# A change to a kernel

A Trainium2 kernel in raw Bass. Each change is traced through the code before it is run; then its result is given, and at the end why.

## The inputs

From the reference program:

~~~python
kernel_name = 'mk_dlrm_tower_d1_rec_r8_9e22c7'
~~~

The reference program's inputs, by name, type and shape:

~~~text
dense_ctx: float32 [2048, 16]
ids: int32 [2048, 40]
tbl_0: float32 [1250, 32]
tbl_1: float32 [1250, 32]
tbl_2: float32 [12500, 32]
tbl_3: float32 [1250, 32]
tbl_4: float32 [1250, 32]
tbl_5: float32 [12500, 32]
tbl_6: float32 [1000, 32]
tbl_7: float32 [12500, 32]
tbl_8: float32 [1250, 32]
tbl_9: float32 [12500, 32]
tbl_10: float32 [1250, 32]
tbl_11: float32 [125000, 32]
tbl_12: float32 [12500, 32]
tbl_13: float32 [125000, 32]
tbl_14: float32 [1250, 32]
tbl_15: float32 [12500, 32]
tbl_16: float32 [125000, 32]
tbl_17: float32 [125000, 32]
tbl_18: float32 [12500, 32]
tbl_19: float32 [125000, 32]
tbl_20: float32 [1250, 32]
tbl_21: float32 [1250, 32]
tbl_22: float32 [12500, 32]
tbl_23: float32 [1000, 32]
tbl_24: float32 [12500, 32]
tbl_25: float32 [125000, 32]
tbl_26: float32 [1000, 32]
tbl_27: float32 [12500, 32]
tbl_28: float32 [1250, 32]
tbl_29: float32 [12500, 32]
tbl_30: float32 [1000, 32]
tbl_31: float32 [1250, 32]
tbl_32: float32 [1000, 32]
tbl_33: float32 [12500, 32]
tbl_34: float32 [1000, 32]
tbl_35: float32 [1000, 32]
tbl_36: float32 [1250, 32]
tbl_37: float32 [12500, 32]
tbl_38: float32 [1250, 32]
tbl_39: float32 [1000, 32]
W_top1: float32 [796, 512]
b_top1: float32 [512]
W_top2: float32 [512, 256]
b_top2: float32 [256]
W_top3: float32 [256, 1]
L0_rec_W: float32 [780, 32, 32]
~~~

## The kernel

This version passes the check below.

~~~python
from contextlib import ExitStack
import concourse.bass as bass
from concourse import mybir
F32 = mybir.dt.float32
F32R = mybir.dt.float32r
I32 = mybir.dt.int32
ALU = mybir.AluOpType
ACT = mybir.ActivationFunctionType
P = 128
BATCH, FIELDS, EMB = 2048, 40, 32
DENSE = 16
H1, H2 = 512, 256
TILES = BATCH // P
CHUNK = 2 * P
CHUNKS = BATCH // CHUNK
O1, O2 = H1 // P, H2 // P
BLOCK, SMALL = 16, 8
HOT = (6, 23, 26, 30)
HOTS = len(HOT)
ORDER = [f for f in range(FIELDS) if f not in HOT] + list(HOT)
GATHERED = FIELDS - HOTS
GROUP = 8
GROUPS = 5
A1, A2, B1, B2, S1 = range(GROUPS)
GROUP_SIZE = [GROUP, GROUP, GROUP, GROUP, SMALL - HOTS]
RAWS, ETS = 6, 3
QUARTER = 4
V_A, V_B, V_S, V_ROW = 0, 24, 48, 60
VOCAB, PART = 1000, 125
PARTS = VOCAB // PART
PAIRS = HOTS // 2
HOT_RING = 3
SLOTS = 25
PIECES, A_BANKS = 2 * SLOTS, 3
CLASSES = 7
CLASS_OF = [s // 4 for s in range(24)] + [6]
CLASS_END = [3, 7, 11, 15, 19, 23, 24]
ROWS = [120, 128, 120, 128, 128, 128, 112]
BUF_OF = [0, 1, 0, 1, 0, 1, 2]
OWN, CROSS = (0, 2), (1, 3, 4, 5)
HALVED = (1, 4)
HALF = EMB // 2
Z_BANKS = 2
def sources_of_slot(s):
    k, at = CLASS_OF[s], s % 4
    if k in OWN:
        base = 0 if k == 0 else BLOCK
        n = 8 if at < 2 else 7
        return [(base + 4 * at + u, 256 * u, [base + (4 * at + u + 1 + i) % BLOCK for i in range(n)]) for u in range(4)]
    if k in CROSS:
        first = {1: BLOCK, 3: BLOCK + GROUP, 4: 2 * BLOCK, 5: 2 * BLOCK}[k] + 2 * at
        base = BLOCK if k == 5 else 0
        return [(first + u, 512 * u, [base + i for i in range(BLOCK)]) for u in range(2)]
    out = []
    for j in range(SMALL):
        n = 4 if j < 4 else 3
        out.append((2 * BLOCK + j, 128 * j if j < 4 else 512 + 96 * (j - 4),
                    [2 * BLOCK + (j + 1 + i) % SMALL for i in range(n)]))
    return out
def k_base(s):
    k, at = CLASS_OF[s], s % 4
    if k in OWN and at > 1:
        return 64 + 28 * (at - 2)
    return 0 if k == 6 else 32 * at
SOURCES = [sources_of_slot(s) for s in range(SLOTS)]
W_WIDTH = [sum(EMB * len(x[2]) for x in SOURCES[s]) for s in range(SLOTS)]
W_AT = [sum(W_WIDTH[:s]) for s in range(SLOTS + 1)]
assert len({frozenset((j, i)) for x in SOURCES for j, _, met in x for i in met}) == FIELDS * (FIELDS - 1) // 2
assert W_AT[SLOTS] == FIELDS * (FIELDS - 1) // 2 * EMB
HI_AT = [-9, -7, -2, 2, 8]
T_AT = [-8, -6, -1, 3, 9]
COPY_AT = [-7, -5, 0, 4, 10]
V_AT = [-5, -4, -1, 3, 11]
V_LAST = [4, 4, 5, 5, 6]
ET_FROM = [0, 2, 4, 10, 16]
ET_LAST = [9 - SLOTS, 15 - SLOTS, 24 - SLOTS, 1, 3]
HOT_AT = [[-23 + 3 * k for k in range(PARTS)], [1 + 2 * k for k in range(PARTS)]]
HOT_COPY_AT = [0, 16]
HOT_FIRST = [[9 * p + k for k in range(PARTS)] for p in range(PAIRS)]
HOT_FIRST_COPY_AT = [8, 17]
HOT_FROM = [18, 19]
HOT_V_AT = 18
HOT_V_COPY_AT = [19, SLOTS + 1]
SUM_AT = [[end + 2 + i for i in range(4)] for end in CLASS_END[:6]] + [[29]]
Z_COPY_AT = [9, 13, 17, 21, 25, 29, 30]
R_AT = [[16, 17], [18, 19], [20, 21], [22, 23], [26, 27], [30, 31], [32, 33]]
R_FIRST = [[26, 26], [27, 27], [28, 28], [29, 29], [30, 30], [31, 31], [32, 33]]
R_RELU_AT = 34
T2_AT = [35, 36]
T2_RELU_AT = 37
T3_AT, Y_AT = 38, 39
DENSE_AT = 12
W_AHEAD = 14
STAGE = 6
FIRST = -W_AHEAD - 2
END = TILES * SLOTS
LAST = END + Y_AT - SLOTS + 1
def groups_at(n, at):
    return [(t, g) for g in range(GROUPS) for t in [(n - at[g]) // SLOTS]
            if (n - at[g]) % SLOTS == 0 and 0 <= t < TILES]
def tile_at(n, at):
    t, rest = divmod(n - at, SLOTS)
    return t if rest == 0 and 0 <= t < TILES else None
def hot_at(n):
    out = []
    for p in range(PAIRS):
        for k in range(PARTS):
            c, rest = divmod(n - HOT_AT[p][k], 2 * SLOTS)
            if rest == 0 and 0 < c < CHUNKS:
                out.append((c, p, k))
            if n == HOT_FIRST[p][k]:
                out.append((0, p, k))
    return out
def hot_copies_at(n):
    out = [(0, p) for p in range(PAIRS) if n == HOT_FIRST_COPY_AT[p]]
    for p in range(PAIRS):
        c, rest = divmod(n - HOT_COPY_AT[p], 2 * SLOTS)
        if rest == 0 and 0 < c < CHUNKS:
            out.append((c, p))
    return out
def chunk_at(n, at):
    c, rest = divmod(n - at, 2 * SLOTS)
    return c if rest == 0 and 0 <= c < CHUNKS else None
def sums_at(n):
    out = []
    for k in range(CLASSES):
        count = 8 if k == 6 else HALF if k in HALVED else EMB
        for i, at in enumerate(SUM_AT[k]):
            if (t := tile_at(n, at)) is not None:
                out.append((t, k, range(count * i // len(SUM_AT[k]), count * (i + 1) // len(SUM_AT[k])), count))
    return out
def rows_gathered(q):
    return 16 * sum(GROUP_SIZE[r % GROUPS] for r in range(q % RAWS, q + 1, RAWS))
HELD_BEFORE = [4 - CLASSES, 5 - CLASSES, 0, 1, 2, 3, 6 - CLASSES]
def build(nc, ids, ids_hot, tables, w, dense, w1, b1, w2, b2, w3, ident, pick, rows, out):
    with ExitStack() as ctx:
        def sb(name, shape, dt=F32):
            return ctx.enter_context(nc.sbuf_tensor(name, shape, dt))
        def psum(name, shape):
            return ctx.enter_context(nc.psum_tensor(name, shape, F32))
        def sem(name):
            return ctx.enter_context(nc.semaphore(name))
        w_sb = sb("w_sb", [P, W_AT[SLOTS]])
        ids_sb = sb("ids_sb", [P, 2, QUARTER, GATHERED], I32)
        raw = sb("raw", [P, RAWS, GROUP, EMB])
        hl = sb("hl", [P, GROUP, 2, EMB])
        et = sb("et", [P, ETS, GROUP, P])
        et_hot = sb("et_hot", [P, HOTS, CHUNK])
        vt = sb("vt", [P, EMB, V_ROW])
        prod = sb("prod", [P, 2, EMB, P])
        prod_s = sb("prod_s", [P, EMB, 28])
        zt = sb("zt", [P, CLASSES, P])
        w1_sb = sb("w1_sb", [P, CLASSES, H1])
        w2_sb = sb("w2_sb", [P, O1, H2])
        w3_sb = sb("w3_sb", [P, O2])
        b1_sb = sb("b1_sb", [P, O1])
        b2_sb = sb("b2_sb", [P, O2])
        h1_sb = sb("h1_sb", [P, O1, P])
        h2_sb = sb("h2_sb", [P, O2, P])
        y_sb = sb("y_sb", [1, P])
        id_sb = sb("id_sb", [P, P])
        pick_sb = sb("pick_sb", [P, EMB])
        table = sb("table", [P, HOTS, PARTS, 2, EMB])
        hot_ids = sb("hot_ids", [P, 2, CHUNK], I32)
        rows_sb = sb("rows_sb", [P, PARTS])
        hot = sb("hot", [P, HOT_RING, 2, CHUNK])
        w1_flat = w1_sb[:].rearrange("p k o -> p (k o)")
        stage = [w1_flat[64 * (i % 2):64 * (i % 2) + 64, 1024 * (i // 2):1024 * (i // 2) + 1024] for i in range(STAGE)]
        table_in = prod[0:PART, 1].rearrange("p e k -> p (e k)")[:, 0:HOTS * PARTS * EMB] \
            .rearrange("p (f k e) -> p f k e", f=HOTS, k=PARTS)
        pick_in = prod[:, 1, EMB - 1, 0:EMB]
        a_ps = psum("a_ps", [P, A_BANKS, 512])
        z_ps = psum("z_ps", [P, Z_BANKS, 512])
        t_ps = psum("t_ps", [P, GROUP // 2, P])
        o_ps = psum("o_ps", [P, 2, CHUNK])
        h_ps = psum("h_ps", [P, O1, P])
        const_in = sem("const_in")
        ids_in = [sem(f"ids_in{i}") for i in range(2)]
        tables_in = sem("tables_in")
        top_in = sem("top_in")
        w_in = [sem(f"w_in{i}") for i in range(STAGE)]
        w_high = sem("w_high")
        w_low = sem("w_low")
        pick_ready = sem("pick_ready")
        table_high = sem("table_high")
        table_low = sem("table_low")
        gathered = [sem(f"gathered{i}") for i in range(RAWS)]
        h_split = sem("h_split")
        l_split = sem("l_split")
        e_transposed = sem("e_transposed")
        e_copied = sem("e_copied")
        et_in = [sem(f"et_in{i}") for i in range(ETS)]
        v_ready = sem("v_ready")
        hot_ids_in = sem("hot_ids_in")
        hot_distance = sem("hot_distance")
        hot_ready = sem("hot_ready")
        hot_read = sem("hot_read")
        hot_copied = sem("hot_copied")
        hot_in = [sem(f"hot_in{p}") for p in range(PAIRS)]
        hot_v_done = sem("hot_v_done")
        hot_v_ready = sem("hot_v_ready")
        a_ready = sem("a_ready")
        a_free = [sem(f"a_free{i}") for i in range(A_BANKS)]
        half_ready = sem("half_ready")
        z_summed = sem("z_summed")
        z_copied = sem("z_copied")
        z_read = sem("z_read")
        dense_in = sem("dense_in")
        h1_ready = sem("h1_ready")
        top2_done = sem("top2_done")
        h2_ready = sem("h2_ready")
        top3_done = sem("top3_done")
        y_ready = sem("y_ready")
        y_out = sem("y_out")
        def products(t, k):
            x = PIECES * t + 2 * CLASS_END[k] + 1
            return a_free[x % A_BANKS], x // A_BANKS + 1
        block = ctx.enter_context(nc.Block())
        @block.sync
        def _(sp):
            def weights_of(s):
                if s >= STAGE:
                    sp.wait_ge(w_low, s - STAGE + 1)
                for r in range(2):
                    sp.dma_start(stage[s % STAGE][EMB * r:EMB * r + EMB, 0:W_WIDTH[s]],
                                 w[:, W_AT[s]:W_AT[s + 1]]).then_inc(w_in[s % STAGE], 16)
            def ids_of(h):
                if h >= 2:
                    sp.wait_ge(v_ready, GROUPS * QUARTER * (h - 1))
                sp.dma_start(ids_sb[:, h % 2], ids[:, QUARTER * h:QUARTER * h + QUARTER]).then_inc(ids_in[h % 2], 16)
            def hot_ids_of(c, p):
                if 2 * c + p:
                    sp.wait_ge(hot_distance, PARTS * (2 * c + p))
                sp.dma_start(hot_ids[0:PART], ids_hot[2 * p:2 * p + 2, CHUNK * c:CHUNK * c + CHUNK]
                             .unsqueeze(0).broadcast_to([PART, 2, CHUNK])).then_inc(hot_ids_in, 16)
            def sources_of(t, g):
                q, size = GROUPS * t + g, GROUP_SIZE[g]
                n = q % ETS
                sp.wait_ge(e_copied, q + 1)
                sp.dma_start(et[64:128, n, 0:size:2, :], et[0:64, n, 0:size:2, :]).then_inc(et_in[n], 16)
                sp.dma_start(et[0:64, n, 1:size:2, :], et[64:128, n, 1:size:2, :]).then_inc(et_in[n], 16)
            def tables_of():
                for i in range(HOTS):
                    sp.dma_start(table_in[:, i], tables[GATHERED + i].rearrange("(p k) e -> p k e", p=PART)) \
                        .then_inc(tables_in, 16)
            def top_of():
                sp.wait_ge(w_low, SLOTS)
                sp.dma_start(w1_sb[:], w1).then_inc(top_in, 16)
                sp.dma_start(w2_sb[:], w2).then_inc(top_in, 16)
                sp.dma_start(b1_sb[:], b1).then_inc(top_in, 16)
                sp.dma_start(b2_sb[:], b2).then_inc(top_in, 16)
                sp.dma_start(w3_sb[:], w3).then_inc(top_in, 16)
            def hot_sources_of(c, p):
                sp.wait_ge(hot_copied, 2 * c + p + 1)
                sp.dma_start(et_hot[64:128, 2 * p:2 * p + 2, :], et_hot[0:64, 2 * p:2 * p + 2, :]).then_inc(hot_in[p], 16)
            def dense_of(t):
                if t:
                    sp.wait_ge(z_read, CLASSES * t)
                sp.dma_start(zt[112:128, CLASSES - 1, :], dense[:, P * t:P * t + P]).then_inc(dense_in, 16)
            def result_of(t):
                sp.wait_ge(y_ready, t + 1)
                sp.dma_start(out[:, P * t:P * t + P], y_sb[:]).then_inc(y_out, 16)
            ids_of(0)
            for s in range(STAGE - 2):
                weights_of(s)
            for n in range(FIRST, LAST):
                if STAGE - 2 <= n - FIRST + STAGE - 2 < SLOTS:
                    weights_of(n - FIRST + STAGE - 2)
                if n == FIRST + 2:
                    hot_ids_of(0, 0)
                    tables_of()
                if n == FIRST + 4:
                    ids_of(1)
                if n == SLOTS - W_AHEAD + 1:
                    top_of()
                for c, p, k in hot_at(n + 2):
                    if k == PARTS - 1 and 2 * c + p + 1 < 2 * CHUNKS:
                        hot_ids_of(c + p, 1 - p)
                for t, g in groups_at(n, COPY_AT):
                    sources_of(t, g)
                for c, p in hot_copies_at(n):
                    hot_sources_of(c, p)
                if (t := tile_at(n, DENSE_AT)) is not None:
                    dense_of(t)
                if (t := tile_at(n, Y_AT)) is not None:
                    result_of(t)
                if (t := tile_at(n, SLOTS - 1)) is not None and t % QUARTER == 0 and 0 < t < TILES - QUARTER:
                    ids_of(t // QUARTER + 1)
            sp.wait_ge(y_out, 16 * TILES)
        @block.gpsimd
        def _(pool):
            for t in range(TILES):
                if t % QUARTER == 0:
                    pool.wait_ge(ids_in[t // QUARTER % 2], 16 * (t // QUARTER // 2 + 1))
                for g in range(GROUPS):
                    q = GROUPS * t + g
                    if q >= RAWS:
                        pool.wait_ge(l_split, q - RAWS + 1)
                        pool.wait_ge(v_ready, q - RAWS + 1)
                    for i in range(GROUP_SIZE[g]):
                        f = GROUP * g + i
                        pool.indirect_dma_start(
                            out=raw[:, q % RAWS, i, :], out_offset=None, in_=tables[f],
                            in_offset=bass.IndirectOffsetOnAxis(
                                ap=ids_sb[:, t // QUARTER % 2, t % QUARTER, f:f + 1], axis=0),
                        ).then_inc(gathered[q % RAWS], 16)
        @block.tensor
        def _(pe):
            mm = nc.tensor.matmul
            def sources(t, g):
                q = GROUPS * t + g
                pe.wait_ge(l_split, q + 1)
                if q:
                    pe.wait_ge(e_copied, q)
                for u in range(GROUP_SIZE[g] // 2):
                    pair = hl[:, 2 * u:2 * u + 2].rearrange("p f s e -> p (f s e)")
                    last = nc.tensor.transpose(t_ps[:, u, :], pair, id_sb[:])
                last.then_inc(e_transposed, 1)
            def hot_sources(c, p, k):
                unit = PARTS * (2 * c + p) + k
                if unit == 0:
                    pe.wait_ge(table_low, 1)
                if k == 0 and p:
                    pe.wait_ge(hot_copied, 2 * c + 1)
                elif k == 0 and c:
                    pe.wait_ge(hot_v_ready, 2 * c)
                pe.wait_ge(hot_ready, unit + 1)
                for i in range(2):
                    of = table[0:PART, 2 * p + i, k].rearrange("p s e -> p (s e)")
                    last = mm(o_ps[0:64, i, :], of.bitcast(F32R),
                              hot[0:PART, unit % HOT_RING, i, :].bitcast(F32R),
                              start=k == 0 and i == 0, stop=k == PARTS - 1, skip_group_check=True)
                last.then_inc(hot_read, 1)
            def hot_values(c):
                for p in range(PAIRS):
                    pe.wait_ge(hot_in[p], 16 * (c + 1))
                for h in range(2):
                    for i in range(HOTS):
                        last = mm(o_ps[:, 0, P * h + EMB * i:P * h + EMB * i + EMB],
                                  et_hot[:, i, P * h:P * h + P].bitcast(F32R), pick_sb[:].bitcast(F32R),
                                  start=h == 0 and i == 0, stop=True, skip_group_check=True)
                last.then_inc(hot_v_done, 1)
            def a_of(x):
                (t, piece), bank = divmod(x, PIECES), x % A_BANKS
                s, half = divmod(piece, 2)
                if x >= A_BANKS:
                    pe.wait_ge(a_free[bank], x // A_BANKS)
                if t == 0 and half == 0:
                    pe.wait_ge(w_low, s + 1)
                if half == 0:
                    for g in range(GROUPS):
                        if ET_FROM[g] == s:
                            q = GROUPS * t + g
                            pe.wait_ge(et_in[q % ETS], 32 * (q // ETS + 1))
                    for p in range(PAIRS):
                        if HOT_FROM[p] == s and t % 2 == 0:
                            pe.wait_ge(hot_in[p], 16 * (t // 2 + 1))
                halved = CLASS_OF[s] in HALVED
                at = W_AT[s] + (512 * half if halved else 0)
                for j, column, met in SOURCES[s]:
                    width = EMB * len(met)
                    if halved:
                        column, width = 512 * half + column // 2, width // 2
                    if column // 512 == half:
                        if j < GATHERED:
                            of = et[:, (GROUPS * t + j // GROUP) % ETS, j % GROUP, :]
                        else:
                            of = et_hot[:, j - GATHERED, P * (t % 2):P * (t % 2) + P]
                        last = mm(a_ps[:, bank, column % 512:column % 512 + width], of.bitcast(F32R),
                                  w_sb[:, at:at + width].bitcast(F32R), start=True, stop=True, skip_group_check=True)
                    at += width
                last.then_inc(a_ready, 1)
            def sums_of(t, k, places, count):
                c, rows = CLASSES * t + k, ROWS[k]
                if places[0] == 0:
                    pe.wait_ge(*products(t, k))
                    if c >= Z_BANKS:
                        pe.wait_ge(z_copied, c - Z_BANKS + 1)
                for e in places:
                    if k == CLASSES - 1:
                        of = prod_s[:].rearrange("p e k -> p (e k)")[:, rows * e:rows * e + rows]
                    else:
                        of = prod[:, BUF_OF[k], e, 0:rows]
                    last = mm(z_ps[0:rows, c % Z_BANKS, 0:P], of, id_sb[:], is_transpose=True,
                              start=e == 0, stop=e == count - 1, skip_group_check=True)
                if places[-1] == count - 1:
                    last.then_inc(z_summed, 1)
            def top1(t, k, half):
                if half == 0:
                    pe.wait_ge(z_copied, CLASSES * t + k + 1)
                    if k == 0:
                        if t:
                            pe.wait_ge(y_ready, t)
                        else:
                            pe.wait_ge(top_in, 16 * 5)
                    if k == CLASSES - 1:
                        pe.wait_ge(dense_in, 16 * (t + 1))
                rows = P if k == CLASSES - 1 else ROWS[k]
                for o in (2 * half, 2 * half + 1):
                    last = mm(h_ps[:, o, :], w1_sb[0:rows, k, P * o:P * o + P], zt[0:rows, k, :],
                              start=k == 0 and o == 0, stop=k == CLASSES - 1, skip_group_check=True)
                if half:
                    last.then_inc(z_read, 1)
            def top2(t, half):
                if half == 0:
                    pe.wait_ge(h1_ready, t + 1)
                for k in (2 * half, 2 * half + 1):
                    for o in range(O2):
                        last = mm(h_ps[:, o, :], w2_sb[:, k, P * o:P * o + P], h1_sb[:, k, :],
                                  start=k == 0 and o == 0, stop=k == O1 - 1, skip_group_check=True)
                if half:
                    last.then_inc(top2_done, 1)
            def top3(t):
                pe.wait_ge(h2_ready, t + 1)
                for k in range(O2):
                    last = mm(h_ps[0:1, 0, :], w3_sb[:, k:k + 1], h2_sb[:, k, :], start=k == 0, stop=k == O2 - 1)
                last.then_inc(top3_done, 1)
            pe.wait_ge(const_in, 16 * 3)
            pe.wait_ge(pick_ready, 1)
            for n in range(FIRST, LAST):
                if 0 <= n < END:
                    a_of(2 * n)
                for t, k, places, count in sums_at(n):
                    sums_of(t, k, places, count)
                for t, g in groups_at(n, T_AT):
                    sources(t, g)
                if 0 <= n < END:
                    a_of(2 * n + 1)
                for c, p, k in hot_at(n):
                    hot_sources(c, p, k)
                if (c := chunk_at(n, HOT_V_AT)) is not None:
                    hot_values(c)
                for k in range(CLASSES):
                    for half in range(2):
                        t = 0 if n == R_FIRST[k][half] else tile_at(n, R_AT[k][half]) or None
                        if t is not None:
                            top1(t, k, half)
                for half in range(2):
                    if (t := tile_at(n, T2_AT[half])) is not None:
                        top2(t, half)
                if (t := tile_at(n, T3_AT)) is not None:
                    top3(t)
        @block.scalar
        def _(act):
            copy = nc.scalar.activation
            def weights_high(s):
                half = 64 * (s % 2)
                act.wait_ge(w_in[s % STAGE], 32 * (s // STAGE + 1))
                copy(w_sb[half:half + 64, W_AT[s]:W_AT[s + 1]].bitcast(F32R), stage[s % STAGE][:, 0:W_WIDTH[s]],
                     ACT.Copy).then_inc(w_high, 1)
            def split_high(t, g):
                q, size = GROUPS * t + g, GROUP_SIZE[g]
                act.wait_ge(gathered[q % RAWS], rows_gathered(q))
                if q:
                    act.wait_ge(e_transposed, q)
                copy(hl[:, 0:size, 0, :].bitcast(F32R), raw[:, q % RAWS, 0:size, :], ACT.Copy).then_inc(h_split, 1)
            def copy_sources(t, g):
                q, half = GROUPS * t + g, GROUP_SIZE[g] // 2
                n = q % ETS
                act.wait_ge(e_transposed, q + 1)
                if SLOTS * t + ET_LAST[g] >= 0:
                    act.wait_ge(a_ready, 2 * (SLOTS * t + ET_LAST[g] + 1))
                copy(et[0:64, n, 0:2 * half:2, :].bitcast(F32R), t_ps[0:64, 0:half], ACT.Copy)
                copy(et[64:128, n, 1:2 * half:2, :].bitcast(F32R), t_ps[64:128, 0:half], ACT.Copy).then_inc(e_copied, 1)
            def met_fields(t, g):
                q, size = GROUPS * t + g, GROUP_SIZE[g]
                act.wait_ge(gathered[q % RAWS], rows_gathered(q))
                if t:
                    act.wait_ge(*products(t - 1, V_LAST[g]))
                of = raw[:, q % RAWS, 0:size, :].rearrange("p f e -> p e f")
                at = [V_A, V_A + GROUP, V_B, V_B + GROUP, V_S][g]
                last = copy(vt[:, :, at:at + size], of, ACT.Copy)
                if g in (A1, B1):
                    last = copy(vt[:, :, at + BLOCK:at + BLOCK + GROUP], of, ACT.Copy)
                if g == S1:
                    last = copy(vt[:, :, at + SMALL:at + SMALL + 3], of[:, :, 0:3], ACT.Copy)
                last.then_inc(v_ready, 1)
            def hot_distances(c, p, k):
                unit = PARTS * (2 * c + p) + k
                act.wait_ge(hot_ids_in, 16 * (2 * c + p + 1))
                if unit == 0:
                    act.wait_ge(const_in, 16 * 3)
                if unit >= HOT_RING:
                    act.wait_ge(hot_read, unit - HOT_RING + 1)
                copy(hot[0:PART, unit % HOT_RING].bitcast(F32R), hot_ids[0:PART], ACT.Abs,
                     bias=rows_sb[0:PART, k:k + 1]).then_inc(hot_distance, 1)
            def hot_rows(c, p, k):
                unit = PARTS * (2 * c + p) + k
                act.wait_ge(hot_distance, unit + 1)
                of = hot[0:PART, unit % HOT_RING]
                copy(of.bitcast(F32R), of, ACT.Relu, bias=1.0, scale=-1.0).then_inc(hot_ready, 1)
            def copy_hot(c, p):
                act.wait_ge(hot_read, PARTS * (2 * c + p + 1))
                if c:
                    act.wait_ge(a_ready, PIECES * 2 * c)
                copy(et_hot[0:64, 2 * p:2 * p + 2, :].bitcast(F32R), o_ps[0:64], ACT.Copy).then_inc(hot_copied, 1)
            def hot_met(t):
                act.wait_ge(hot_v_done, t // 2 + 1)
                if t:
                    act.wait_ge(*products(t - 1, CLASSES - 1))
                of = o_ps[:, 0, P * (t % 2):P * (t % 2) + P].rearrange("p (f e) -> p e f", f=HOTS)
                copy(vt[:, :, V_S + SMALL - HOTS:V_S + SMALL], of, ACT.Copy).then_inc(hot_v_ready, 1)
            def copy_sums(t, k):
                c, rows = CLASSES * t + k, ROWS[k]
                act.wait_ge(z_summed, c + 1)
                if t:
                    act.wait_ge(z_read, c - CLASSES + 1)
                copy(zt[0:rows, k, :], z_ps[0:rows, c % Z_BANKS, 0:P], ACT.Copy).then_inc(z_copied, 1)
            def relu1(t):
                act.wait_ge(z_read, CLASSES * (t + 1))
                for o in range(O1):
                    last = copy(h1_sb[:, o, :], h_ps[:, o, :], ACT.Relu, bias=b1_sb[:, o:o + 1])
                last.then_inc(h1_ready, 1)
            def relu2(t):
                act.wait_ge(top2_done, t + 1)
                for o in range(O2):
                    last = copy(h2_sb[:, o, :], h_ps[:, o, :], ACT.Relu, bias=b2_sb[:, o:o + 1])
                last.then_inc(h2_ready, 1)
            def result(t):
                act.wait_ge(top3_done, t + 1)
                if t:
                    act.wait_ge(y_out, 16 * t)
                copy(y_sb[:], h_ps[0:1, 0, :], ACT.Copy).then_inc(y_ready, 1)
            act.dma_start(id_sb[:], ident).then_inc(const_in, 16)
            act.dma_start(rows_sb[0:PART], rows).then_inc(const_in, 16)
            act.dma_start(pick_in, pick).then_inc(const_in, 16)
            for n in range(FIRST, LAST):
                if 0 <= n + W_AHEAD < SLOTS:
                    weights_high(n + W_AHEAD)
                if n == -4:
                    act.wait_ge(tables_in, 16 * HOTS)
                    copy(table[0:PART, :, :, 0, :].bitcast(F32R), table_in, ACT.Copy).then_inc(table_high, 1)
                for c, p, k in hot_at(n + 1):
                    hot_rows(c, p, k)
                for t, g in groups_at(n, HI_AT):
                    split_high(t, g)
                for t, g in groups_at(n, COPY_AT):
                    copy_sources(t, g)
                for c, p in hot_copies_at(n):
                    copy_hot(c, p)
                for k in range(CLASSES):
                    if (t := tile_at(n, Z_COPY_AT[k])) is not None:
                        copy_sums(t, k)
                for t, g in groups_at(n, V_AT):
                    met_fields(t, g)
                for h in range(2):
                    if (c := chunk_at(n, HOT_V_COPY_AT[h])) is not None:
                        hot_met(2 * c + h)
                if (t := tile_at(n, R_RELU_AT)) is not None:
                    relu1(t)
                if (t := tile_at(n, T2_RELU_AT)) is not None:
                    relu2(t)
                if (t := tile_at(n, Y_AT)) is not None:
                    result(t)
                for c, p, k in hot_at(n + 2):
                    hot_distances(c, p, k)
        @block.vector
        def _(dve):
            tt = nc.vector.tensor_tensor
            def weights_low(s):
                dve.wait_ge(w_high, s + 1)
                half = 64 * (s % 2)
                high = w_sb[half:half + 64, W_AT[s]:W_AT[s + 1]]
                low = w_sb[64 - half:128 - half, W_AT[s]:W_AT[s + 1]]
                tt(low.bitcast(F32R), stage[s % STAGE][:, 0:W_WIDTH[s]], high, ALU.subtract).then_inc(w_low, 1)
            def split_low(t, g):
                q, size = GROUPS * t + g, GROUP_SIZE[g]
                dve.wait_ge(h_split, q + 1)
                tt(hl[:, 0:size, 1, :].bitcast(F32R), raw[:, q % RAWS, 0:size, :], hl[:, 0:size, 0, :],
                   ALU.subtract).then_inc(l_split, 1)
            def windows(place, count, width):
                of = vt[:, :, place:place + width]
                step, offset = of.ap[0], of.offset
                return bass.AP(of.tensor, offset, [list(step), [1, count], [V_ROW, EMB], [1, width]])
            def multiply(x):
                t, piece = divmod(x, PIECES)
                s, half = divmod(piece, 2)
                k, at, column = CLASS_OF[s], s % 4, k_base(s)
                dve.wait_ge(a_ready, x + 1)
                if half == 0:
                    if s == 0 or k != CLASS_OF[s - 1]:
                        held = CLASSES * t + HELD_BEFORE[k] + 1
                        if held > 0:
                            dve.wait_ge(z_summed, held)
                    for g, first in ((A2, 0), (B2, 8), (S1, 24)):
                        if s == first:
                            dve.wait_ge(v_ready, GROUPS * t + g + 1)
                    if k == CLASSES - 1:
                        dve.wait_ge(hot_v_ready, t + 1)
                a = a_ps[:, x % A_BANKS]
                if k in HALVED:
                    place, column = V_B if k == 5 else V_A, column
                    a = a.rearrange("p (j e i) -> p j e i", j=2, e=HALF)
                    of = vt[:, HALF * half:HALF * half + HALF, place:place + BLOCK]
                    of = of.unsqueeze(1).broadcast_to([P, 2, HALF, BLOCK])
                    if half == 0:
                        to = prod[:, BUF_OF[k], 0:HALF, column:column + 2 * BLOCK].rearrange("p e (j i) -> p j e i", j=2)
                        tt(to, a, of, ALU.mult).then_inc(a_free[x % A_BANKS], 1)
                    else:
                        tt(a, a, of, ALU.mult).then_inc(half_ready, 1)
                    return
                if k in CROSS:
                    place, column = V_B if k == 5 else V_A, column + BLOCK * half
                    last = tt(prod[:, BUF_OF[k], :, column:column + BLOCK], a.rearrange("p (e i) -> p e i", e=EMB),
                              vt[:, :, place:place + BLOCK], ALU.mult)
                else:
                    if k in OWN:
                        count, width = 2, 8 if at < 2 else 7
                        place = (V_A if k == 0 else V_B) + 4 * at + 2 * half + 1
                        to = prod[:, BUF_OF[k], :, column + 2 * width * half:column + 2 * width * (half + 1)]
                        of = a.rearrange("p (j x) -> p j x", j=2)[:, :, 0:EMB * width]
                    else:
                        count, width, place = 4, 4 - half, V_S + 4 * half + 1
                        to = prod_s[:, :, 16 * half:16 * half + 4 * width]
                        of = a[:, 0:4 * EMB * width].rearrange("p (j x) -> p j x", j=4)
                    last = tt(to.rearrange("p e (j i) -> p j e i", j=count), of.rearrange("p j (e i) -> p j e i", e=EMB),
                              windows(place, count, width), ALU.mult)
                last.then_inc(a_free[x % A_BANKS], 1)
            def add_halves(n):
                t, s = divmod(n, SLOTS)
                k, column, bank = CLASS_OF[s], k_base(s), (2 * n + 1) % A_BANKS
                done = sum(CLASS_OF[r] in HALVED for r in range(s))
                dve.wait_ge(half_ready, 4 * len(HALVED) * t + done + 1)
                of = prod[:, BUF_OF[k], 0:HALF, column:column + 2 * BLOCK].rearrange("p e (j i) -> p j e i", j=2)
                tt(of, a_ps[:, bank].rearrange("p (j e i) -> p j e i", j=2, e=HALF), of, ALU.add).then_inc(a_free[bank], 1)
            dve.wait_ge(const_in, 16 * 3)
            nc.vector.tensor_copy(pick_sb[:].bitcast(F32R), pick_in).then_inc(pick_ready, 1)
            for n in range(FIRST, LAST):
                if 0 <= n + W_AHEAD < SLOTS:
                    weights_low(n + W_AHEAD)
                if n == -4:
                    dve.wait_ge(table_high, 1)
                    tt(table[0:PART, :, :, 1, :].bitcast(F32R), table_in, table[0:PART, :, :, 0, :],
                       ALU.subtract).then_inc(table_low, 1)
                late = 0 < n <= END and CLASS_OF[(n - 1) % SLOTS] in HALVED
                if 0 <= n < END:
                    multiply(2 * n)
                if late:
                    add_halves(n - 1)
                if 0 <= n < END:
                    multiply(2 * n + 1)
                for t, g in groups_at(n, HI_AT):
                    split_low(t, g)
def kernel(**inputs):
    import numpy as np
    import concourse.bacc as bacc
    from concourse.bass_utils import run_bass_kernel_spmd
    nc = bacc.Bacc("TRN2", target_bir_lowering=False, num_devices=1)
    arrays = {}
    def given(name, a):
        arrays[name] = np.ascontiguousarray(a)
        return nc.dram_tensor(name, a.shape, mybir.dt.from_np(a.dtype), kind="ExternalInput").ap()
    i_of, j_of = np.triu_indices(FIELDS, k=1)
    pair = -np.ones((FIELDS, FIELDS), np.int64)
    pair[i_of, j_of] = np.arange(len(i_of))
    ids_in = np.asarray(inputs["ids"])
    ids = ids_in[:, ORDER[:GATHERED]].reshape(TILES, P, GATHERED).transpose(1, 0, 2)
    w_in = np.asarray(inputs["L0_rec_W"])
    w = np.zeros((EMB, W_AT[SLOTS]), w_in.dtype)
    w1_in = np.asarray(inputs["W_top1"])
    w1 = np.zeros((P, CLASSES, H1), w1_in.dtype)
    for s in range(SLOTS):
        at, row = W_AT[s], k_base(s)
        for j, _, met in SOURCES[s]:
            block = w[:, at:at + EMB * len(met)].reshape(EMB, EMB, len(met))
            for n, i in enumerate(met):
                source, other = ORDER[j], ORDER[i]
                k = pair[min(source, other), max(source, other)]
                block[:, :, n] = w_in[k] if source < other else w_in[k].T
                if CLASS_OF[s] < CLASSES - 1:
                    w1[row + n, CLASS_OF[s]] = w1_in[k]
                else:
                    w1[row + n:112:28, -1] = w1_in[k]
            w[:, at:at + EMB * len(met)] = block.reshape(EMB, -1)
            at, row = at + EMB * len(met), row + len(met)
        if CLASS_OF[s] in HALVED:
            both = w[:, W_AT[s]:W_AT[s + 1]].reshape(EMB, 2, 2, HALF * BLOCK)
            w[:, W_AT[s]:W_AT[s + 1]] = both.transpose(0, 2, 1, 3).reshape(EMB, -1)
    w1[112:128, -1] = w1_in[len(i_of):]
    pick = np.zeros((P, EMB), np.float32)
    pick[0:EMB] = pick[EMB:2 * EMB] = np.eye(EMB)
    args = [
        given("ids_d", ids),
        given("ids_hot_d", ids_in[:, ORDER[GATHERED:]].T),
        [given(f"tbl_{f}_d", np.asarray(inputs[f"tbl_{f}"])) for f in ORDER],
        given("w_d", w),
        given("dense_d", np.asarray(inputs["dense_ctx"]).T),
        given("w_top1_d", w1),
        given("b_top1_d", np.asarray(inputs["b_top1"]).reshape(O1, P).T),
        given("w_top2_d", np.asarray(inputs["W_top2"]).reshape(O1, P, H2).transpose(1, 0, 2)),
        given("b_top2_d", np.asarray(inputs["b_top2"]).reshape(O2, P).T),
        given("w_top3_d", np.asarray(inputs["W_top3"]).reshape(O2, P).T),
        given("ident_d", np.eye(P, dtype=np.float32)),
        given("pick_d", pick),
        given("rows_d", -(np.arange(PART)[:, None] * PARTS + np.arange(PARTS)[None, :]).astype(np.float32)),
    ]
    y = nc.dram_tensor("y_d", (1, BATCH), F32, kind="ExternalOutput").ap()
    build(nc, *args, y)
    r = run_bass_kernel_spmd(nc, [arrays], core_ids=[0])
    return r.results[0]["y_d"].reshape(BATCH, 1)
~~~

## The check

Each version is built for the chip and then run in the instruction-level simulator with its race detector on. The run must end, and the outputs must be finite and agree with the reference within bounds. A version can fail by a data race, a semaphore race, a deadlock, NaN or inf, wrong values, a read of memory that it has not written, or a refusal by the build. The simulator fills memory that was never written with NaN and refuses most reads of bytes that still belong to an earlier tile.

## Change 1, to the kernel above

~~~diff
--- before.py
+++ after.py
@@ -15,7 +15,7 @@
 CHUNKS = BATCH // CHUNK
 O1, O2 = H1 // P, H2 // P
 BLOCK, SMALL = 16, 8
-HOT = (6, 23, 26, 30)
+HOT = (6, 23, 26, 30, 32, 34)
 HOTS = len(HOT)
 ORDER = [f for f in range(FIELDS) if f not in HOT] + list(HOT)
 GATHERED = FIELDS - HOTS
@@ -30,6 +30,7 @@
 PARTS = VOCAB // PART
 PAIRS = HOTS // 2
 HOT_RING = 3
+HOT_ETS = PAIRS + 1
 SLOTS = 25
 PIECES, A_BANKS = 2 * SLOTS, 3
 CLASSES = 7
@@ -38,7 +39,7 @@
 ROWS = [120, 128, 120, 128, 128, 128, 112]
 BUF_OF = [0, 1, 0, 1, 0, 1, 2]
 OWN, CROSS = (0, 2), (1, 3, 4, 5)
-HALVED = (1, 4)
+HALVED = (1, 3, 5)
 HALF = EMB // 2
 Z_BANKS = 2
 def sources_of_slot(s):
@@ -74,13 +75,13 @@
 V_LAST = [4, 4, 5, 5, 6]
 ET_FROM = [0, 2, 4, 10, 16]
 ET_LAST = [9 - SLOTS, 15 - SLOTS, 24 - SLOTS, 1, 3]
-HOT_AT = [[-23 + 3 * k for k in range(PARTS)], [1 + 2 * k for k in range(PARTS)]]
-HOT_COPY_AT = [0, 16]
-HOT_FIRST = [[9 * p + k for k in range(PARTS)] for p in range(PAIRS)]
-HOT_FIRST_COPY_AT = [8, 17]
-HOT_FROM = [18, 19]
-HOT_V_AT = 18
-HOT_V_COPY_AT = [19, SLOTS + 1]
+HOT_AT = [[at + 2 * k for k in range(PARTS)] for at in (-33, -17, 1)]
+HOT_COPY_AT = [-18, 0, 16]
+HOT_FIRST = [[at + k for k in range(PARTS)] for at in (-6, 2, 10)]
+HOT_FIRST_COPY_AT = [2, 10, 18]
+TABLE_AT = -8
+HOT_FROM = [17, 18, 19]
+HOT_V_AT, HOT_V_COPY_AT = 21, 22
 SUM_AT = [[end + 2 + i for i in range(4)] for end in CLASS_END[:6]] + [[29]]
 Z_COPY_AT = [9, 13, 17, 21, 25, 29, 30]
 R_AT = [[16, 17], [18, 19], [20, 21], [22, 23], [26, 27], [30, 31], [32, 33]]
@@ -118,9 +119,6 @@
         if rest == 0 and 0 < c < CHUNKS:
             out.append((c, p))
     return out
-def chunk_at(n, at):
-    c, rest = divmod(n - at, 2 * SLOTS)
-    return c if rest == 0 and 0 <= c < CHUNKS else None
 def sums_at(n):
     out = []
     for k in range(CLASSES):
@@ -145,9 +143,9 @@
         raw = sb("raw", [P, RAWS, GROUP, EMB])
         hl = sb("hl", [P, GROUP, 2, EMB])
         et = sb("et", [P, ETS, GROUP, P])
-        et_hot = sb("et_hot", [P, HOTS, CHUNK])
+        et_hot = sb("et_hot", [P, HOT_ETS, 2, CHUNK])
         vt = sb("vt", [P, EMB, V_ROW])
-        prod = sb("prod", [P, 2, EMB, P])
+        prod = [sb("prod0", [P, EMB, P]), sb("prod1", [P, HALF, P])]
         prod_s = sb("prod_s", [P, EMB, 28])
         zt = sb("zt", [P, CLASSES, P])
         w1_sb = sb("w1_sb", [P, CLASSES, H1])
@@ -166,9 +164,9 @@
         hot = sb("hot", [P, HOT_RING, 2, CHUNK])
         w1_flat = w1_sb[:].rearrange("p k o -> p (k o)")
         stage = [w1_flat[64 * (i % 2):64 * (i % 2) + 64, 1024 * (i // 2):1024 * (i // 2) + 1024] for i in range(STAGE)]
-        table_in = prod[0:PART, 1].rearrange("p e k -> p (e k)")[:, 0:HOTS * PARTS * EMB] \
+        table_in = prod[1][0:PART].rearrange("p e k -> p (e k)")[:, 0:HOTS * PARTS * EMB] \
             .rearrange("p (f k e) -> p f k e", f=HOTS, k=PARTS)
-        pick_in = prod[:, 1, EMB - 1, 0:EMB]
+        pick_in = prod[1][:, HALF - 1, 0:EMB]
         a_ps = psum("a_ps", [P, A_BANKS, 512])
         z_ps = psum("z_ps", [P, Z_BANKS, 512])
         t_ps = psum("t_ps", [P, GROUP // 2, P])
@@ -196,7 +194,7 @@
         hot_ready = sem("hot_ready")
         hot_read = sem("hot_read")
         hot_copied = sem("hot_copied")
-        hot_in = [sem(f"hot_in{p}") for p in range(PAIRS)]
+        hot_in = [sem(f"hot_in{i}") for i in range(HOT_ETS)]
         hot_v_done = sem("hot_v_done")
         hot_v_ready = sem("hot_v_ready")
         a_ready = sem("a_ready")
@@ -229,8 +227,8 @@
                     sp.wait_ge(v_ready, GROUPS * QUARTER * (h - 1))
                 sp.dma_start(ids_sb[:, h % 2], ids[:, QUARTER * h:QUARTER * h + QUARTER]).then_inc(ids_in[h % 2], 16)
             def hot_ids_of(c, p):
-                if 2 * c + p:
-                    sp.wait_ge(hot_distance, PARTS * (2 * c + p))
+                if PAIRS * c + p:
+                    sp.wait_ge(hot_distance, PARTS * (PAIRS * c + p))
                 sp.dma_start(hot_ids[0:PART], ids_hot[2 * p:2 * p + 2, CHUNK * c:CHUNK * c + CHUNK]
                              .unsqueeze(0).broadcast_to([PART, 2, CHUNK])).then_inc(hot_ids_in, 16)
             def sources_of(t, g):
@@ -251,8 +249,10 @@
                 sp.dma_start(b2_sb[:], b2).then_inc(top_in, 16)
                 sp.dma_start(w3_sb[:], w3).then_inc(top_in, 16)
             def hot_sources_of(c, p):
-                sp.wait_ge(hot_copied, 2 * c + p + 1)
-                sp.dma_start(et_hot[64:128, 2 * p:2 * p + 2, :], et_hot[0:64, 2 * p:2 * p + 2, :]).then_inc(hot_in[p], 16)
+                pair = PAIRS * c + p
+                n = pair % HOT_ETS
+                sp.wait_ge(hot_copied, pair + 1)
+                sp.dma_start(et_hot[64:128, n], et_hot[0:64, n]).then_inc(hot_in[n], 16)
             def dense_of(t):
                 if t:
                     sp.wait_ge(z_read, CLASSES * t)
@@ -274,8 +274,8 @@
                 if n == SLOTS - W_AHEAD + 1:
                     top_of()
                 for c, p, k in hot_at(n + 2):
-                    if k == PARTS - 1 and 2 * c + p + 1 < 2 * CHUNKS:
-                        hot_ids_of(c + p, 1 - p)
+                    if k == PARTS - 1 and PAIRS * c + p + 1 < PAIRS * CHUNKS:
+                        hot_ids_of(*divmod(PAIRS * c + p + 1, PAIRS))
                 for t, g in groups_at(n, COPY_AT):
                     sources_of(t, g)
                 for c, p in hot_copies_at(n):
@@ -312,18 +312,18 @@
                 pe.wait_ge(l_split, q + 1)
                 if q:
                     pe.wait_ge(e_copied, q)
+                if g == B1 and t:
+                    pe.wait_ge(hot_v_ready, t)
                 for u in range(GROUP_SIZE[g] // 2):
                     pair = hl[:, 2 * u:2 * u + 2].rearrange("p f s e -> p (f s e)")
                     last = nc.tensor.transpose(t_ps[:, u, :], pair, id_sb[:])
                 last.then_inc(e_transposed, 1)
             def hot_sources(c, p, k):
-                unit = PARTS * (2 * c + p) + k
+                unit = PARTS * (PAIRS * c + p) + k
                 if unit == 0:
                     pe.wait_ge(table_low, 1)
-                if k == 0 and p:
-                    pe.wait_ge(hot_copied, 2 * c + 1)
-                elif k == 0 and c:
-                    pe.wait_ge(hot_v_ready, 2 * c)
+                elif k == 0:
+                    pe.wait_ge(hot_copied, PAIRS * c + p)
                 pe.wait_ge(hot_ready, unit + 1)
                 for i in range(2):
                     of = table[0:PART, 2 * p + i, k].rearrange("p s e -> p (s e)")
@@ -331,15 +331,15 @@
                               hot[0:PART, unit % HOT_RING, i, :].bitcast(F32R),
                               start=k == 0 and i == 0, stop=k == PARTS - 1, skip_group_check=True)
                 last.then_inc(hot_read, 1)
-            def hot_values(c):
-                for p in range(PAIRS):
-                    pe.wait_ge(hot_in[p], 16 * (c + 1))
-                for h in range(2):
-                    for i in range(HOTS):
-                        last = mm(o_ps[:, 0, P * h + EMB * i:P * h + EMB * i + EMB],
-                                  et_hot[:, i, P * h:P * h + P].bitcast(F32R), pick_sb[:].bitcast(F32R),
-                                  start=h == 0 and i == 0, stop=True, skip_group_check=True)
+            def hot_values(t):
+                pe.wait_ge(e_copied, min(GROUPS * (t + 1) + 2, GROUPS * TILES))
+                for i in range(HOTS):
+                    last = mm(t_ps[:, 0:2, :].rearrange("p u x -> p (u x)")[:, EMB * i:EMB * i + EMB],
+                              hot_of(t, i), pick_sb[:].bitcast(F32R), start=i == 0, stop=True, skip_group_check=True)
                 last.then_inc(hot_v_done, 1)
+            def hot_of(t, i):
+                pair = PAIRS * (t // 2) + i // 2
+                return et_hot[:, pair % HOT_ETS, i % 2, P * (t % 2):P * (t % 2) + P].bitcast(F32R)
             def a_of(x):
                 (t, piece), bank = divmod(x, PIECES), x % A_BANKS
                 s, half = divmod(piece, 2)
@@ -354,7 +354,8 @@
                             pe.wait_ge(et_in[q % ETS], 32 * (q // ETS + 1))
                     for p in range(PAIRS):
                         if HOT_FROM[p] == s and t % 2 == 0:
-                            pe.wait_ge(hot_in[p], 16 * (t // 2 + 1))
+                            pair = PAIRS * (t // 2) + p
+                            pe.wait_ge(hot_in[pair % HOT_ETS], 16 * (pair // HOT_ETS + 1))
                 halved = CLASS_OF[s] in HALVED
                 at = W_AT[s] + (512 * half if halved else 0)
                 for j, column, met in SOURCES[s]:
@@ -363,10 +364,10 @@
                         column, width = 512 * half + column // 2, width // 2
                     if column // 512 == half:
                         if j < GATHERED:
-                            of = et[:, (GROUPS * t + j // GROUP) % ETS, j % GROUP, :]
+                            of = et[:, (GROUPS * t + j // GROUP) % ETS, j % GROUP, :].bitcast(F32R)
                         else:
-                            of = et_hot[:, j - GATHERED, P * (t % 2):P * (t % 2) + P]
-                        last = mm(a_ps[:, bank, column % 512:column % 512 + width], of.bitcast(F32R),
+                            of = hot_of(t, j - GATHERED)
+                        last = mm(a_ps[:, bank, column % 512:column % 512 + width], of,
                                   w_sb[:, at:at + width].bitcast(F32R), start=True, stop=True, skip_group_check=True)
                     at += width
                 last.then_inc(a_ready, 1)
@@ -380,7 +381,7 @@
                     if k == CLASSES - 1:
                         of = prod_s[:].rearrange("p e k -> p (e k)")[:, rows * e:rows * e + rows]
                     else:
-                        of = prod[:, BUF_OF[k], e, 0:rows]
+                        of = prod[BUF_OF[k]][:, e, 0:rows]
                     last = mm(z_ps[0:rows, c % Z_BANKS, 0:P], of, id_sb[:], is_transpose=True,
                               start=e == 0, stop=e == count - 1, skip_group_check=True)
                 if places[-1] == count - 1:
@@ -428,8 +429,8 @@
                     a_of(2 * n + 1)
                 for c, p, k in hot_at(n):
                     hot_sources(c, p, k)
-                if (c := chunk_at(n, HOT_V_AT)) is not None:
-                    hot_values(c)
+                if (t := tile_at(n, HOT_V_AT)) is not None:
+                    hot_values(t)
                 for k in range(CLASSES):
                     for half in range(2):
                         t = 0 if n == R_FIRST[k][half] else tile_at(n, R_AT[k][half]) or None
@@ -473,11 +474,11 @@
                 if g in (A1, B1):
                     last = copy(vt[:, :, at + BLOCK:at + BLOCK + GROUP], of, ACT.Copy)
                 if g == S1:
-                    last = copy(vt[:, :, at + SMALL:at + SMALL + 3], of[:, :, 0:3], ACT.Copy)
+                    last = copy(vt[:, :, at + SMALL:at + SMALL + size], of, ACT.Copy)
                 last.then_inc(v_ready, 1)
             def hot_distances(c, p, k):
-                unit = PARTS * (2 * c + p) + k
-                act.wait_ge(hot_ids_in, 16 * (2 * c + p + 1))
+                unit = PARTS * (PAIRS * c + p) + k
+                act.wait_ge(hot_ids_in, 16 * (PAIRS * c + p + 1))
                 if unit == 0:
                     act.wait_ge(const_in, 16 * 3)
                 if unit >= HOT_RING:
@@ -485,21 +486,25 @@
                 copy(hot[0:PART, unit % HOT_RING].bitcast(F32R), hot_ids[0:PART], ACT.Abs,
                      bias=rows_sb[0:PART, k:k + 1]).then_inc(hot_distance, 1)
             def hot_rows(c, p, k):
-                unit = PARTS * (2 * c + p) + k
+                unit = PARTS * (PAIRS * c + p) + k
                 act.wait_ge(hot_distance, unit + 1)
                 of = hot[0:PART, unit % HOT_RING]
                 copy(of.bitcast(F32R), of, ACT.Relu, bias=1.0, scale=-1.0).then_inc(hot_ready, 1)
             def copy_hot(c, p):
-                act.wait_ge(hot_read, PARTS * (2 * c + p + 1))
-                if c:
-                    act.wait_ge(a_ready, PIECES * 2 * c)
-                copy(et_hot[0:64, 2 * p:2 * p + 2, :].bitcast(F32R), o_ps[0:64], ACT.Copy).then_inc(hot_copied, 1)
+                pair = PAIRS * c + p
+                act.wait_ge(hot_read, PARTS * (pair + 1))
+                if pair >= HOT_ETS:
+                    act.wait_ge(a_ready, PIECES * 2 * ((pair - HOT_ETS) // PAIRS + 1))
+                    act.wait_ge(hot_v_done, 2 * ((pair - HOT_ETS) // PAIRS + 1))
+                copy(et_hot[0:64, pair % HOT_ETS].bitcast(F32R), o_ps[0:64], ACT.Copy).then_inc(hot_copied, 1)
             def hot_met(t):
-                act.wait_ge(hot_v_done, t // 2 + 1)
+                act.wait_ge(hot_v_done, t + 1)
                 if t:
                     act.wait_ge(*products(t - 1, CLASSES - 1))
-                of = o_ps[:, 0, P * (t % 2):P * (t % 2) + P].rearrange("p (f e) -> p e f", f=HOTS)
-                copy(vt[:, :, V_S + SMALL - HOTS:V_S + SMALL], of, ACT.Copy).then_inc(hot_v_ready, 1)
+                of = t_ps[:, 0:2, :].rearrange("p u x -> p (u x)")[:, 0:EMB * HOTS].rearrange("p (f e) -> p e f", f=HOTS)
+                at = V_S + SMALL - HOTS
+                copy(vt[:, :, at:at + HOTS], of, ACT.Copy)
+                copy(vt[:, :, at + SMALL:at + SMALL + 1], of[:, :, 0:1], ACT.Copy).then_inc(hot_v_ready, 1)
             def copy_sums(t, k):
                 c, rows = CLASSES * t + k, ROWS[k]
                 act.wait_ge(z_summed, c + 1)
@@ -527,7 +532,7 @@
             for n in range(FIRST, LAST):
                 if 0 <= n + W_AHEAD < SLOTS:
                     weights_high(n + W_AHEAD)
-                if n == -4:
+                if n == TABLE_AT:
                     act.wait_ge(tables_in, 16 * HOTS)
                     copy(table[0:PART, :, :, 0, :].bitcast(F32R), table_in, ACT.Copy).then_inc(table_high, 1)
                 for c, p, k in hot_at(n + 1):
@@ -543,9 +548,8 @@
                         copy_sums(t, k)
                 for t, g in groups_at(n, V_AT):
                     met_fields(t, g)
-                for h in range(2):
-                    if (c := chunk_at(n, HOT_V_COPY_AT[h])) is not None:
-                        hot_met(2 * c + h)
+                if (t := tile_at(n, HOT_V_COPY_AT)) is not None:
+                    hot_met(t)
                 if (t := tile_at(n, R_RELU_AT)) is not None:
                     relu1(t)
                 if (t := tile_at(n, T2_RELU_AT)) is not None:
@@ -594,20 +598,20 @@
                     of = vt[:, HALF * half:HALF * half + HALF, place:place + BLOCK]
                     of = of.unsqueeze(1).broadcast_to([P, 2, HALF, BLOCK])
                     if half == 0:
-                        to = prod[:, BUF_OF[k], 0:HALF, column:column + 2 * BLOCK].rearrange("p e (j i) -> p j e i", j=2)
+                        to = prod[BUF_OF[k]][:, 0:HALF, column:column + 2 * BLOCK].rearrange("p e (j i) -> p j e i", j=2)
                         tt(to, a, of, ALU.mult).then_inc(a_free[x % A_BANKS], 1)
                     else:
                         tt(a, a, of, ALU.mult).then_inc(half_ready, 1)
                     return
                 if k in CROSS:
                     place, column = V_B if k == 5 else V_A, column + BLOCK * half
-                    last = tt(prod[:, BUF_OF[k], :, column:column + BLOCK], a.rearrange("p (e i) -> p e i", e=EMB),
+                    last = tt(prod[BUF_OF[k]][:, :, column:column + BLOCK], a.rearrange("p (e i) -> p e i", e=EMB),
                               vt[:, :, place:place + BLOCK], ALU.mult)
                 else:
                     if k in OWN:
                         count, width = 2, 8 if at < 2 else 7
                         place = (V_A if k == 0 else V_B) + 4 * at + 2 * half + 1
-                        to = prod[:, BUF_OF[k], :, column + 2 * width * half:column + 2 * width * (half + 1)]
+                        to = prod[BUF_OF[k]][:, :, column + 2 * width * half:column + 2 * width * (half + 1)]
                         of = a.rearrange("p (j x) -> p j x", j=2)[:, :, 0:EMB * width]
                     else:
                         count, width, place = 4, 4 - half, V_S + 4 * half + 1
@@ -621,14 +625,14 @@
                 k, column, bank = CLASS_OF[s], k_base(s), (2 * n + 1) % A_BANKS
                 done = sum(CLASS_OF[r] in HALVED for r in range(s))
                 dve.wait_ge(half_ready, 4 * len(HALVED) * t + done + 1)
-                of = prod[:, BUF_OF[k], 0:HALF, column:column + 2 * BLOCK].rearrange("p e (j i) -> p j e i", j=2)
+                of = prod[BUF_OF[k]][:, 0:HALF, column:column + 2 * BLOCK].rearrange("p e (j i) -> p j e i", j=2)
                 tt(of, a_ps[:, bank].rearrange("p (j e i) -> p j e i", j=2, e=HALF), of, ALU.add).then_inc(a_free[bank], 1)
             dve.wait_ge(const_in, 16 * 3)
             nc.vector.tensor_copy(pick_sb[:].bitcast(F32R), pick_in).then_inc(pick_ready, 1)
             for n in range(FIRST, LAST):
                 if 0 <= n + W_AHEAD < SLOTS:
                     weights_low(n + W_AHEAD)
-                if n == -4:
+                if n == TABLE_AT:
                     dve.wait_ge(table_high, 1)
                     tt(table[0:PART, :, :, 1, :].bitcast(F32R), table_in, table[0:PART, :, :, 0, :],
                        ALU.subtract).then_inc(table_low, 1)
~~~

### Trace

1. The diff in order.
- `HOT` grows to six fields: HOTS 6, GATHERED 34, PAIRS 3, and GROUP_SIZE becomes [8,8,8,8,2].
- `HOT_ETS` = 4 is a ring over pairs.
- `HALVED` moves from classes (1,4) to (1,3,5).
- New schedule tables: `HOT_AT` starts at -33, -17 and 1 with stride 2. `HOT_FIRST` starts at -6, 2 and 10 with stride 1. Copy times, `TABLE_AT`, `HOT_FROM`, `HOT_V_AT` and `HOT_V_COPY_AT` also change.
- `chunk_at` goes. `et_hot` becomes [P,4,2,256], and `prod` becomes a full and a half buffer.
- `hot_in` is indexed by ring slot; unit numbers use PAIRS.
- The `hot_ids_of` successor becomes a divmod.
- `hot_values` runs per tile into `t_ps`, with a new wait in `sources` for B1.
- `copy_hot` and `hot_met` get new waits, and the vt tail columns change.

2. Space. `prod` goes from 32 KiB to 16+8 KiB, `table` from 8 to 12 KiB, `et_hot` from 4 to 8 KiB, and `ids_sb` shrinks slightly. There is no growth. `table_in` needs 6*8*32 = 1536 of 2048 elements, and `pick_in` sits at 1920, so the two do not overlap.

3. Does the half-size `prod[1]` hold every class it serves? BUF_OF sends classes 1, 3 and 5 there, and all three are now HALVED, so e runs 0..15. Class 4 is whole and uses `prod[0]`, which has 32. In `sums_at`, count is HALF for k in HALVED, so the reads match. The host-side weight permutation uses the same list. This closes.

4. vt columns in the S block. `met_fields` for S1 writes 48,49 and 56,57. `hot_met` writes 50..55 and 58. The class 6 windows are 49..55 (place 49, four of width 4) and 53..58 (place 53, four of width 3). Every read column has a writer, and 58 is field (10 mod 8) = 2, the first hot one. `multiply` at slot 24 waits both `v_ready` and `hot_v_ready, t + 1`.

5. Is `t_ps` shared safely? For tile t, PE runs `hot_values` at 25t+21 after `e_copied` reaches 5(t+1)+2. Those are the A1 and A2 copies of tile t+1, issued by ACT at relative steps 18 and 20. The next transpose is B1 of t+1 at relative step 24, and it waits `hot_v_ready, t` in its own numbering. At the last tile the count is min(82, 80) = 80, which is reached. The columns are 6*32 = 192 of 256. `start=i == 0` clears the bank's bits once and the rest overwrite clear bits, as the Trainium skill's PSUM page describes.

6. Does `hot_values` read et_hot rows 64..127 with no `hot_in` wait? The waits stand in `a_of` at slots 17, 18 and 19 of even tiles, earlier on PE than step 21. Sources 34,35 / 36,37 / 38,39 are indeed used first in those slots.

7. Ring reuse. Pair 3 (c=1, p=0) takes unused slot 3. Pair 4 overwrites pair 0 and waits `a_ready` 100 and `hot_v_done` 2. Pair 8 overwrites pair 4, with c' = 1, and waits 200 and 4. These cover the last reads in the old chunk, and the copy for p=1 at n=50c follows `a_of` of piece 100c-1 at n=50c-1. This closes.

8. Unit order, first chunk. `hot_at` gives units by step: p=0 at -6..1, p=1 at 2..9, p=2 at 10..17. Chunk 1, p=0 comes from `HOT_AT[0][k]` + 50 = 17, 19, ..., 31. Step 17 therefore holds both (0,2,7), which is unit 23, and (1,0,0), which is unit 24. In what order are they returned? The loop is `for p in range(PAIRS)` outside, with the `HOT_AT` test first. At p=0, k=0 the divmod of 17+33 = 50 by 50 gives c=1, rest 0, so (1,0,0) is appended. Only at p=2, k=7 is (0,2,7) appended. The list is [(1,0,0), (0,2,7)]: unit 24 precedes unit 23.

9. Does that reversal hurt? ACT at n=15 runs `for c, p, k in hot_at(n + 2): hot_distances(c, p, k)`, beginning with unit 24. It meets `act.wait_ge(hot_ids_in, 16 * (PAIRS * c + p + 1))`, which is 16*4 = 64. Who raises it to 64? `hot_ids_in` receives 16 each for pairs 0, 1 and 2: the initial call, then the k=7 events at steps 1 and 9. That makes 48. The fourth load is issued by SP at n=15, on event (0,2,7), through `hot_ids_of(*divmod(3, 3))` = (1,0). It first does `sp.wait_ge(hot_distance, PARTS * (PAIRS * c + p))` = 24.

10. `hot_distance` counts completed distances. Units 0..22 have run by ACT n=14, giving 23. The 24th is unit 23's, which comes after the blocked unit 24 on the same ACT stream. ACT waits for SP's load; SP waits for unit 23's distance. No other line increments either semaphore. Did the earlier code avoid the meeting? Its first chunk ended at step 16 and chunk 1 began at 27. In steady state here, p=2 ends at 50c+15 and the next p=0 starts at 50c+17, so only the first chunk collides.

11. Could an earlier step stop or race first? At n=-8 `TABLE_AT` waits `tables_in` 96, fed by six DMAs from n=-14. SP's intervening `w_low` waits follow DVE from n=-16. The distance for unit u at step T-2 needs `hot_read` of unit u-3, issued by PE at T-3 in this stride-1 stretch. Pairs 0 and 1 are copied at n=2 and n=10 on ACT, and the PE waits on `hot_copied` there are met by earlier hot units. The run reaches n=15.

12. Weighing. Layout, columns, ring and PSUM sharing close. The crossed waits at step 17 (ACT for `hot_ids_in` 64, SP for `hot_distance` 24) follow from fixed program order, with no timing involved. The forecast is a run that stops for ever in the first tile.

Verdict before the run: it deadlocks (chance of passing: 3 in 100).

### Result

The version deadlocked.

~~~text
DeadlockException: Deadlock detected!
simulate(): machine quiescent with 13 timeline(s) still parked — deadlock:
  Core 0: SP waits for ACT, ACT waits for SP.
  Core 0: SP is stuck at I-161 (DMACopy, kernel.py:232): hot_distance (Sem131) is 23 and must be >= 24. ACT I-9610 (Activation, kernel.py:486) would add 1, but comes 1 instruction after I-9609, where ACT is stuck; 168 more instructions would add to it.
  Core 0: ACT is stuck at I-9609 (EventSemaphore, just before kernel.py:486): hot_ids_in (Sem130) is 48 and must be >= 64. SP I-161 (DMACopy, kernel.py:232) would add 16, but SP is stuck at it; 20 more instructions would add to it.
  Core 0: PE is stuck at I-2640 (EventSemaphore, just before kernel.py:319): l_split (S
~~~

## Trying a fix

Steps 8 to 10 found this. The message agrees: SP's `hot_distance` is 23 of 24, ACT's `hot_ids_in` 48 of 64; the rest is cut. A repair must make `hot_at` return step 17 in unit order; sorting there serves every caller.

~~~diff
--- before.py
+++ after.py
@@ -112,5 +112,5 @@
             if n == HOT_FIRST[p][k]:
                 out.append((0, p, k))
-    return out
+    return sorted(out)
 def hot_copies_at(n):
     out = [(0, p) for p in range(PAIRS) if n == HOT_FIRST_COPY_AT[p]]
~~~

Unit 23's distance now comes first, SP gets 24, loads, and unit 24 gets 64. Unit 24's distance on ACT at n=15 also needs `hot_read` 22, which PE gives in its own step 15 without needing later ACT work. PE's unit 24 waits for `hot_copied` 3 from ACT at n=18, whose copy needs only unit 23. Neither wait closes a cycle. The main risk is a fault in the tiles never yet reached. Chance of passing: 86 in 100.

The patched version passed the check.

The pass confirms that unit order at step 17 ends the deadlock under the check, which finds no second fault behind it; no chip ran it. The patch cures the fault and gives up nothing of the change. Step 17 stays doubly occupied. "A repair must" is too strong: re-timing the tables so that no step holds two units was another way. The copy's own wait is `hot_read` 24; ACT's queue before it also needs, among others, `e_transposed` 6, given on PE ahead of unit 24.

## Why change 1 failed

Queues run in program order, so a count such as `PARTS * (PAIRS * c + p)` stands for the units below it only if the queue that raises it takes those units before any later one. Before the change the first chunk ended at step 16 and the next began at 27, so no step held two units and `hot_at`'s order did not matter.

The crossed waits are in the fixed instruction order of two queues, so by the code a chip would hang too (not run).

The trace in hindsight. The forecast was right. Steps 8 and 9 decided it, with step 10 closing the circle. Two details are false, and neither changes the outcome. In step 10 the 24th increment in ACT's order is not unit 23's but unit 24's own, the message's I-9610, directly behind the blocked wait. In step 11 DVE's `w_low` increments start at n = -14, where `n + W_AHEAD` reaches 0, not at n = -16. The result settles step 11's doubt that something earlier might stop the run: it got as far as 23 distances. The pass of the patched version, which changes only the order that `hot_at` returns, bears out under the check the closings of steps 3 to 7.

To carry over. When a static schedule is re-timed, list the step at which a special first round meets the regular one, and check that a helper returning several units for one step yields them in the order the semaphore counts assume.
